# A change to a kernel

A Trainium2 kernel in raw Bass. Each change is traced through the code before it is run; then its result is given, and at the end why.

## The reference

~~~python
import numpy as np
import jax
import jax.numpy as jnp
def _softmax(x, axis=-1):
    return jax.nn.softmax(x, axis=axis)
def _gelu(x):
    return jax.nn.gelu(x, approximate=True)
def _silu(x):
    return jax.nn.silu(x)
def _sigmoid(x):
    return jax.nn.sigmoid(x)
def _layernorm(x, axis=-1, eps=1e-05):
    m = jnp.mean(x, axis=axis, keepdims=True)
    v = jnp.var(x, axis=axis, keepdims=True)
    return (x - m) / jnp.sqrt(v + eps)
def _scatter_add(tgt, idx, src, axis=0):
    return tgt.at[idx].add(src)
def _segment_sum(src, seg, n):
    return jax.ops.segment_sum(src, seg, n)
kernel_name = 'mk_adj_preln_d1_adj_r2_474416'
def setup_inputs(seed: int=0):
    np.random.seed(seed)
    _w = jnp.asarray
    def _rec_inputs():
        import jax
        import jax.numpy as jnp
        _gk = jax.random.key(seed)
        x = -9.806e-05 + 1 * jax.random.normal(jax.random.fold_in(_gk, 1), (4096, 64), jnp.float32)
        _a = jax.random.bernoulli(jax.random.fold_in(_gk, 2), 0.00390625, (4096, 4096))
        _af = _a.astype(jnp.float32)
        adj = _af
        return (x, adj)
    x, adj = _rec_inputs()
    def _L0_gnn_setup():
        import jax, jax.numpy as jnp
        import numpy as np
        N, D_IN, D_OUT = (4096, 64, 64)
        MAX_NEIGH = 100
        DECAY = 0.5
        key = jax.random.key(seed)
        k1, k2, k3, k4 = jax.random.split(key, 4)
        stdv = 1.0 / np.sqrt(D_OUT)
        inputs = {'input': jax.random.normal(k1, (N, D_IN), dtype=jnp.float32), 'adj': jax.random.randint(k2, (N, N), 0, 2).astype(jnp.float32), 'weight': jax.random.uniform(k3, (D_IN, D_OUT), minval=-stdv, maxval=stdv, dtype=jnp.float32), 'bias': jax.random.uniform(k4, (D_OUT,), minval=-stdv, maxval=stdv, dtype=jnp.float32)}
        return inputs
    _L0_gnn_all = _L0_gnn_setup()
    _L0_gnn_in = {k: v for k, v in _L0_gnn_all.items() if k in ('weight', 'bias')}
    del _L0_gnn_all
    return {'x': x, 'adj': adj, 'L0_gnn_weight': _L0_gnn_in['weight'], 'L0_gnn_bias': _L0_gnn_in['bias']}
def reference(x, adj, L0_gnn_weight, L0_gnn_bias):
    import jax
    import jax.numpy as jnp
    def _L0_gnn_ref(input, adj, weight, bias):
        import jax, jax.numpy as jnp
        import numpy as np
        N, D_IN, D_OUT = (4096, 64, 64)
        MAX_NEIGH = 100
        DECAY = 0.5
        support = input @ weight
        mask = (adj != 0).astype(support.dtype)
        rank = jnp.cumsum(mask, axis=1)
        deg = rank[:, -1:]
        k = jnp.minimum(deg, float(MAX_NEIGH))
        pos = rank - (deg - k)
        w = mask * jnp.where(pos > 0, DECAY ** (k - pos), 0.0)
        out = w @ support + bias
        return out
    h = jnp.maximum(_layernorm(x, axis=-1), 0.0)
    x = x + _L0_gnn_ref(h, adj, L0_gnn_weight, L0_gnn_bias)
    return x
_drawn_inputs = setup_inputs
def setup_inputs(seed=0):
    import zlib
    import numpy as np
    out = dict(_drawn_inputs(seed))
    spreads = {}
    factors = {}
    for name, (base, spread) in spreads.items():
        noise = np.random.default_rng([zlib.crc32(name.encode()), seed]).standard_normal(out[name].shape)
        drawn = base * np.exp(spread * noise) if base else spread * noise
        out[name] = jnp.asarray(drawn.astype(out[name].dtype))
    for name, factor in factors.items():
        out[name] = (out[name] * factor).astype(out[name].dtype)
    return out
~~~

## The kernel

This version passes the check below.

~~~python
import concourse.bass as bass
from concourse import mybir
from contextlib import ExitStack
def gnn_decay_kernel(nc, x, adj, weight, bias, out):
    fp32 = mybir.dt.float32
    bf16 = mybir.dt.bfloat16
    fp8 = mybir.dt.float8e5
    i16 = mybir.dt.int16
    u16 = mybir.dt.uint16
    u8 = mybir.dt.uint8
    ALU = mybir.AluOpType
    ACT = mybir.ActivationFunctionType
    AX = mybir.AxisListType
    N, D = x.shape
    P = 128
    T = N // P
    NT = N // P
    K = 2
    H = 2
    BEATS = T // H
    NU = NT // K
    LAG = BEATS // 2
    LOADS = 6
    RING = 4
    ACCS = 3
    CHAINS = 2
    MAX_NEIGH = 100
    STEP = 128.0
    OWN = 128 * STEP
    MARK = 4
    MARK_AS_FP8 = 2.0 ** -14
    SCALE = 2.0 ** (127 - MAX_NEIGH)
    EPS = 1e-5
    Q = T // 4
    adj_t = adj.rearrange("(q n) j -> n q j", n=NT)
    out_p = out.rearrange("(q m k) d -> m q k d", m=NU, k=K)
    ctx = ExitStack()
    with ctx:
        def sb(name, shape, dt):
            return ctx.enter_context(nc.sbuf_tensor(name, shape, dt))
        def pb(name, shape, dt):
            return ctx.enter_context(nc.psum_tensor(name, shape, dt))
        def sem(name):
            return ctx.enter_context(nc.semaphore(name))
        adj_f = sb("adj_f", [P, LOADS, N], fp32)
        masks = sb("masks", [P, RING, K, N], u8)
        part1 = sb("part1", [P, K * P * H, 4], u16)
        part2 = sb("part2", [P, K * P * H, 2], u16)
        part3 = sb("part3", [P, K * P * H], u16)
        sums = sb("sums", [P, RING, K, P, H], bf16)
        totals_t = sb("totals_t", [P, 2, K, P], bf16)
        w_t = sb("w_t", [P, CHAINS, 2, K * H * P], bf16)
        support = sb("support", [P, T, 3, D], bf16)
        bias_b = sb("bias_b", [P, D], fp32)
        sum_a = sb("sum_a", [P, K, D], fp32)
        sum_b = sb("sum_b", [P, K, D], fp32)
        x_sb = sb("x_sb", [P, T, D], fp32)
        cen = sb("cen", [P, T, D], fp32)
        h_t = sb("h_t", [P, T // 2, P], fp32)
        sq = sb("sq", [P, T, D], fp32)
        scaled = sq
        rest = sb("rest", [P, T, D], fp32)
        row_sum, mean, sq_sum, var_eps, std, rough, newton_a, newton_b, newton_c, rstd = (
            sb(n, [P, T], fp32) for n in ("row_sum", "mean", "sq_sum", "var_eps", "std", "rough", "newton_a",
                                          "newton_b", "newton_c", "rstd"))
        warm = sb("warm", [P, 1], fp32)
        w2 = sb("w2", [P, P], fp32)
        ident_f = sb("ident_f", [P, P], fp32)
        ident = sb("ident", [P, P], bf16)
        diag_own = sb("diag_own", [P, P], bf16)
        diag_past = sb("diag_past", [P, P], bf16)
        diag_sum = sb("diag_sum", [P, P], bf16)
        behind = sb("behind", [P, P], bf16)
        chain = [pb(f"chain{c}", [P, 512], fp32) for c in range(CHAINS)]
        acc = [pb(f"acc{a}", [P, 512], fp32) for a in range(ACCS)]
        tot = pb("tot", [P, 512], fp32)
        turned = [pb(f"turned{b}", [P, 512], fp32) for b in range(2)]
        x_loaded = [sem(f"x_loaded{f}") for f in range(2)]
        bias_loaded = sem("bias_loaded")
        weight_loaded = sem("weight_loaded")
        adj_loaded = [sem(f"adj_loaded{k}") for k in range(LOADS)]
        zeroed = sem("zeroed")
        w2_zeroed = sem("w2_zeroed")
        consts_ready = sem("consts_ready")
        sum_ready = [sem(f"sum_ready{f}") for f in range(2)]
        mean_ready = [sem(f"mean_ready{f}") for f in range(2)]
        cen_ready = [sem(f"cen_ready{f}") for f in range(2)]
        sq_ready = [sem(f"sq_ready{f}") for f in range(2)]
        sq_sum_ready = [sem(f"sq_sum_ready{f}") for f in range(2)]
        ln_step = [sem(f"ln_step{f}") for f in range(2)]
        std_ready = [sem(f"std_ready{f}") for f in range(2)]
        h_turned = sem("h_turned")
        h_t_ready = sem("h_t_ready")
        support_ps_ready = sem("support_ps_ready")
        scaled_ready = sem("scaled_ready")
        high_ready = sem("high_ready")
        rest_ready = sem("rest_ready")
        middle_ready = sem("middle_ready")
        low_ready = sem("low_ready")
        xb_ready = sem("xb_ready")
        mask_ready = sem("mask_ready")
        halved = sem("halved")
        sums_ready = sem("sums_ready")
        totals_turned = sem("totals_turned")
        totals_t_ready = sem("totals_t_ready")
        chain_ready = [sem(f"chain_ready{c}") for c in range(CHAINS)]
        w_ready = [sem(f"w_ready{c}") for c in range(CHAINS)]
        acc_ready = sem("acc_ready")
        low_added = sem("low_added")
        middle_added = sem("middle_added")
        rows_done = sem("rows_done")
        stored = sem("stored")
        def part_of(tensor, f):
            return tensor[:, :, :].rearrange("p (h e t) d -> p e h t d", h=2, e=2)[:, 1 - f]
        def per_row(tensor, f):
            return tensor[:, :].rearrange("p (h e t) -> p e h t", h=2, e=2)[:, 1 - f]
        def spread(tensor, f):
            return per_row(tensor, f).unsqueeze(3).to_broadcast([P, 2, Q, D])
        def beats_until(u):
            return BEATS * (u // CHAINS)
        block = ctx.enter_context(nc.Block())
        @block.sync
        def _(sp):
            xv = x.rearrange("(p h e t) d -> p e h t d", h=2, e=2, t=Q)
            for f in range(2):
                sp.dma_start(part_of(x_sb, f), xv[:, 1 - f]).then_inc(x_loaded[f], 16)
            for n in range(NT):
                if n >= LOADS:
                    sp.wait_ge(mask_ready, n - LOADS + 1)
                sp.dma_start(adj_f[:, n % LOADS, :], adj_t[n]).then_inc(adj_loaded[n % LOADS], 16)
            for u in range(NU):
                sp.wait_ge(rows_done, u + 1)
                sp.dma_start(out_p[u], x_sb[:, K * u:K * u + K, :]).then_inc(stored, 16)
            sp.wait_ge(stored, 16 * NU)
        @block.gpsimd
        def _(pool):
            nc.gpsimd.memset(warm[:, :], 1.0).then_inc(w2_zeroed, 1)
            nc.gpsimd.memset(w2[:, :], 0.0).then_inc(w2_zeroed, 1)
            for m in (ident_f, ident, diag_own, diag_past, diag_sum):
                nc.gpsimd.memset(m[:, :], 0.0).then_inc(zeroed, 1)
            nc.gpsimd.memset(behind[:, :], -STEP / MARK).then_inc(zeroed, 1)
            pool.wait_ge(zeroed, 6)
            for m, value in ((ident_f, 1.0), (ident, 1.0), (diag_own, OWN / MARK_AS_FP8),
                             (diag_past, -(OWN + STEP) / MARK_AS_FP8), (diag_sum, -STEP / MARK)):
                nc.gpsimd.affine_select(out=m[:, :], in_=m[:, :], compare_op=ALU.not_equal, fill=value, base=0,
                                        pattern=[[-1, P]], channel_multiplier=1).then_inc(consts_ready, 1)
            nc.gpsimd.affine_select(out=behind[:, :], in_=behind[:, :], compare_op=ALU.is_gt, fill=0.0, base=0,
                                    pattern=[[-1, P]], channel_multiplier=1).then_inc(consts_ready, 1)
            pool.wait_ge(mean_ready[1], 1)
            nc.gpsimd.tensor_tensor(part_of(cen, 1), part_of(x_sb, 1), spread(mean, 1),
                                    ALU.subtract).then_inc(cen_ready[1], 1)
            pool.wait_ge(bias_loaded, 16)
            pool.wait_ge(cen_ready[0], 1)
            pool.wait_ge(cen_ready[1], 1)
            nc.gpsimd.tensor_tensor(x_sb[:, :, :], x_sb[:, :, :],
                                    bias_b[:, :].unsqueeze(1).to_broadcast([P, NT, D]),
                                    ALU.add).then_inc(xb_ready, 1)
        @block.scalar
        def _(act):
            act.wait_ge(w2_zeroed, 2)
            act.dma_start(w2[0:D, 0:D], weight).then_inc(weight_loaded, 16)
            act.dma_start(w2[D:2 * D, D:2 * D], weight).then_inc(weight_loaded, 16)
            act.dma_start(bias_b[:, :], bias.rearrange("(a d) -> a d", a=1).to_broadcast([P, D]))\
               .then_inc(bias_loaded, 16)
            nc.scalar.activation(warm[:, :], warm[:, :], ACT.Sqrt)
            def square(f):
                act.wait_ge(cen_ready[f], 1)
                nc.scalar.activation(part_of(sq, f), part_of(cen, f), ACT.Square).then_inc(sq_ready[f], 1)
            def root(f):
                act.wait_ge(ln_step[f], 1)
                nc.scalar.activation(per_row(std, f), per_row(var_eps, f), ACT.Sqrt).then_inc(std_ready[f], 1)
            def turn_h(f, b):
                act.wait_ge(h_turned, 2 * f + 2 - b)
                at = 8 * b + 4 * (1 - f)
                nc.scalar.activation(h_t[:, at:at + 4, :], turned[b][:, :].rearrange("p (a b) -> p a b", a=4),
                                     ACT.Relu).then_inc(h_t_ready, 1)
            def high_part(f):
                act.wait_ge(scaled_ready, 2 * f + 2)
                nc.scalar.activation(part_of(support[:, :, 0, :], f), part_of(scaled, f),
                                     ACT.Copy).then_inc(high_ready, 1)
            def middle_part(f):
                act.wait_ge(rest_ready, f + 1)
                nc.scalar.activation(part_of(support[:, :, 1, :], f), part_of(rest, f),
                                     ACT.Copy).then_inc(middle_ready, 1)
            def turn_out(u):
                act.wait_ge(totals_turned, u + 1)
                b = u % 2
                nc.scalar.activation(totals_t[:, b, :, :],
                                     tot[:, b * K * P:(b + 1) * K * P].rearrange("p (k i) -> p k i", k=K),
                                     ACT.Copy).then_inc(totals_t_ready, 1)
            def weigh(u, s):
                c = u % CHAINS
                act.wait_ge(chain_ready[c], beats_until(u) + s + 1)
                nc.scalar.activation(w_t[:, c, s % 2, :].bitcast(i16), chain[c][:, :], ACT.Relu,
                                     bias=MAX_NEIGH * STEP - OWN).then_inc(w_ready[c], 1)
            square(0)
            turn_h(0, 1)
            turn_h(0, 0)
            root(0)
            high_part(0)
            middle_part(0)
            turn_out(0)
            square(1)
            for g in range(LAG * NU + LAG):
                if g == 1:
                    turn_h(1, 1)
                if g == 2:
                    turn_h(1, 0)
                    root(1)
                if g == 3:
                    high_part(1)
                if g == 4:
                    middle_part(1)
                if g % LAG == LAG - 1 and g // LAG + 1 < NU:
                    turn_out(g // LAG + 1)
                for u in (g // LAG - 1, g // LAG):
                    if 0 <= u < NU:
                        weigh(u, g - LAG * u)
        @block.vector
        def _(dve):
            def mask(n):
                u, k = n // K, n % K
                dve.wait_ge(adj_loaded[n % LOADS], 16 * (n // LOADS + 1))
                if u >= RING and k == 0:
                    dve.wait_ge(chain_ready[u % CHAINS], beats_until(u - RING) + BEATS)
                nc.vector.tensor_scalar(masks[:, u % RING, k, :], adj_f[:, n % LOADS, :], 0.0, float(MARK),
                                        ALU.not_equal, ALU.mult).then_inc(mask_ready, 1)
            def halve(u, l):
                halves = masks[:, u % RING, :, :].rearrange("q k n -> q (k n)").bitcast(u16)\
                    .rearrange("q (c t) -> q c t", t=Q)
                if l == 0:
                    dve.wait_ge(mask_ready, K * (u + 1))
                    nc.vector.tensor_tensor(part1[:, :, :], halves[:, :, 0:4], halves[:, :, 4:8],
                                            ALU.add).then_inc(halved, 1)
                if l == 1:
                    dve.wait_ge(halved, 3 * u + 1)
                    nc.vector.tensor_tensor(part2[:, :, :], part1[:, :, 0:2], part1[:, :, 2:4],
                                            ALU.add).then_inc(halved, 1)
                if l == 2:
                    dve.wait_ge(halved, 3 * u + 2)
                    nc.vector.tensor_tensor(part3[:, :], part2[:, :, 0], part2[:, :, 1],
                                            ALU.add).then_inc(halved, 1)
                if l == 3:
                    dve.wait_ge(halved, 3 * u + 3)
                    if u >= RING:
                        dve.wait_ge(chain_ready[u % CHAINS], beats_until(u - RING) + 1)
                    both = part3[:, :].bitcast(u8).rearrange("q (c e) -> q c e", e=2)
                    nc.vector.tensor_tensor(sums[:, u % RING, :, :, :].rearrange("q k p h -> q (k p h)"),
                                            both[:, :, 0], both[:, :, 1], ALU.add).then_inc(sums_ready, 1)
            def combine(u, part):
                ps = acc[u % ACCS][:, 0:K * 3 * D].rearrange("q (k s d) -> q k s d", k=K, s=3)
                rows = x_sb[:, K * u:K * u + K, :]
                if part == 0:
                    dve.wait_ge(acc_ready, u + 1)
                    nc.vector.tensor_tensor(sum_a[:, :, :], ps[:, :, 2, :], rows, ALU.add).then_inc(low_added, 1)
                if part == 1:
                    dve.wait_ge(low_added, u + 1)
                    nc.vector.tensor_tensor(sum_b[:, :, :], ps[:, :, 1, :], sum_a[:, :, :],
                                            ALU.add).then_inc(middle_added, 1)
                if part == 2:
                    dve.wait_ge(middle_added, u + 1)
                    nc.vector.tensor_tensor(rows, ps[:, :, 0, :], sum_b[:, :, :], ALU.add).then_inc(rows_done, 1)
            def means(f):
                dve.wait_ge(x_loaded[f], 16)
                nc.vector.reduce_sum(per_row(row_sum, f), part_of(x_sb, f), AX.X).then_inc(sum_ready[f], 1)
                dve.wait_ge(sum_ready[f], 1)
                nc.vector.tensor_scalar(per_row(mean, f), per_row(row_sum, f), 1.0 / D, None,
                                        ALU.mult).then_inc(mean_ready[f], 1)
            def variance(f):
                dve.wait_ge(sq_ready[f], 1)
                nc.vector.reduce_sum(per_row(sq_sum, f), part_of(sq, f), AX.X).then_inc(sq_sum_ready[f], 1)
                dve.wait_ge(sq_sum_ready[f], 1)
                nc.vector.tensor_scalar(per_row(var_eps, f), per_row(sq_sum, f), 1.0 / D, EPS, ALU.mult,
                                        ALU.add).then_inc(ln_step[f], 1)
            def deviation(f):
                dve.wait_ge(std_ready[f], 1)
                nc.vector.reciprocal(per_row(rough, f), per_row(std, f)).then_inc(ln_step[f], 1)
                dve.wait_ge(ln_step[f], 2)
                nc.vector.tensor_tensor(per_row(newton_a, f), per_row(rough, f), per_row(rough, f),
                                        ALU.mult).then_inc(ln_step[f], 1)
                dve.wait_ge(ln_step[f], 3)
                nc.vector.tensor_tensor(per_row(newton_b, f), per_row(newton_a, f), per_row(var_eps, f),
                                        ALU.mult).then_inc(ln_step[f], 1)
                dve.wait_ge(ln_step[f], 4)
                nc.vector.tensor_scalar(per_row(newton_c, f), per_row(newton_b, f), -0.5 * SCALE, 1.5 * SCALE,
                                        ALU.mult, ALU.add).then_inc(ln_step[f], 1)
                dve.wait_ge(ln_step[f], 5)
                nc.vector.tensor_tensor(per_row(rstd, f), per_row(newton_c, f), per_row(rough, f),
                                        ALU.mult).then_inc(ln_step[f], 1)
            def scale(f):
                dve.wait_ge(ln_step[f], 6)
                for b in (1, 0):
                    dve.wait_ge(support_ps_ready, 2 * f + 2 - b)
                    ts = slice(T // 2 * b + Q * (1 - f), T // 2 * b + Q * (2 - f))
                    nc.vector.tensor_tensor(scaled[:, ts, :], acc[1 + b][:, :].rearrange("p (t d) -> p t d", d=D),
                                            rstd[:, ts].unsqueeze(2).to_broadcast([P, Q, D]),
                                            ALU.mult).then_inc(scaled_ready, 1)
            def rest_part(f):
                dve.wait_ge(high_ready, f + 1)
                nc.vector.tensor_tensor(part_of(rest, f), part_of(scaled, f), part_of(support[:, :, 0, :], f),
                                        ALU.subtract).then_inc(rest_ready, 1)
            def low_part(f):
                dve.wait_ge(middle_ready, f + 1)
                nc.vector.tensor_tensor(part_of(support[:, :, 2, :], f), part_of(rest, f),
                                        part_of(support[:, :, 1, :], f), ALU.subtract).then_inc(low_ready, 1)
            means(0)
            dve.wait_ge(mean_ready[0], 1)
            nc.vector.tensor_tensor(part_of(cen, 0), part_of(x_sb, 0), spread(mean, 0),
                                    ALU.subtract).then_inc(cen_ready[0], 1)
            means(1)
            mask(0)
            variance(0)
            deviation(0)
            scale(0)
            rest_part(0)
            mask(1)
            low_part(0)
            for l in range(4):
                halve(0, l)
            mask(2)
            variance(1)
            deviation(1)
            mask(3)
            scale(1)
            for l in range(4):
                halve(1, l)
                if l == 0:
                    rest_part(1)
                if l == 2:
                    low_part(1)
            dve.wait_ge(xb_ready, 1)
            for u in range(2, NU + 2):
                for k in range(K):
                    if u < NU:
                        mask(K * u + k)
                for l in range(4):
                    if u < NU:
                        halve(u, l)
                    if u >= 4 and l < 3:
                        combine(u - 4, l)
            for u in (NU - 2, NU - 1):
                for part in range(3):
                    combine(u, part)
        @block.tensor
        def _(pe):
            def turn_h(f, b):
                pe.wait_ge(cen_ready[f], 1)
                if f:
                    pe.wait_ge(h_t_ready, 2 - b)
                for q in range(4):
                    t = T // 2 * b + Q * (1 - f) + 2 * q
                    last = nc.tensor.transpose(turned[b][:, q * P:(q + 1) * P],
                                               cen[:, t:t + 2, :].rearrange("p t d -> p (t d)"), ident_f[:, :])
                last.then_inc(h_turned, 1)
            def make_support(f, b):
                pe.wait_ge(h_t_ready, 2 * f + 2 - b)
                if f:
                    pe.wait_ge(scaled_ready, 2)
                for q in range(4):
                    last = nc.tensor.matmul(acc[1 + b][:, q * P:(q + 1) * P], h_t[:, 8 * b + 4 * (1 - f) + q, :],
                                            w2[:, :], start=True, stop=True)
                last.then_inc(support_ps_ready, 1)
            def turn_totals(u):
                pe.wait_ge(sums_ready, u + 1)
                for k in range(K):
                    at = (u % 2 * K + k) * P
                    for h in range(H):
                        last = nc.tensor.matmul(tot[:, at:at + P], sums[:, u % RING, k, :, h], ident[:, :],
                                                start=(k == 0 and h == 0), stop=(h == H - 1), skip_group_check=True)
                last.then_inc(totals_turned, 1)
            def column(u, k, t):
                return masks[:, u % RING, k, :].bitcast(fp8).rearrange("q (p t) -> q p t", t=T)[:, :, t]
            def base(u):
                c, b = u % CHAINS, u % 2
                pe.wait_ge(totals_t_ready, u + 1)
                if u >= CHAINS:
                    pe.wait_ge(w_ready[c], beats_until(u))
                of = chain[c][:, :].rearrange("p (k h i) -> p h k i", k=K, h=H)
                for h in range(H):
                    nc.tensor.matmul(of[:, h], behind[:, :], totals_t[:, b, :, :],
                                     start=(h == 0), stop=False, skip_group_check=True)
                for k in range(K):
                    nc.tensor.matmul(of[:, 1, k], sums[:, u % RING, k, :, 1], diag_sum[:, :],
                                     start=False, stop=False, skip_group_check=True)
            def count(u, s):
                c = u % CHAINS
                if s == 0:
                    base(u)
                else:
                    pe.wait_ge(w_ready[c], beats_until(u) + s)
                for k in range(K):
                    for h in range(H):
                        t = T - 1 - BEATS * h - s
                        at = (k * H + h) * P
                        if s:
                            nc.tensor.matmul(chain[c][:, at:at + P], column(u, k, t + 1), diag_past[:, :],
                                             start=False, stop=False, skip_group_check=True)
                        last = nc.tensor.matmul(chain[c][:, at:at + P], column(u, k, t), diag_own[:, :],
                                                start=False, stop=True, skip_group_check=True)
                last.then_inc(chain_ready[c], 1)
            def product(u, s):
                c, a = u % CHAINS, u % ACCS
                if u == 0 and s % Q == 0:
                    pe.wait_ge(low_ready, s // Q + 1)
                if s == 0 and u >= ACCS:
                    pe.wait_ge(rows_done, u - ACCS + 1)
                if s == BEATS - 1:
                    pe.wait_ge(w_ready[c], beats_until(u) + BEATS)
                for k in range(K):
                    for h in range(H):
                        t = T - 1 - BEATS * h - s
                        at = (k * H + h) * P
                        last = nc.tensor.matmul(acc[a][:, k * 3 * D:(k + 1) * 3 * D], w_t[:, c, s % 2, at:at + P],
                                                support[:, t, :, :].rearrange("p s d -> p (s d)"),
                                                start=(s == 0 and k == 0 and h == 0),
                                                stop=(s == BEATS - 1 and h == H - 1), skip_group_check=True)
                if s == BEATS - 1:
                    last.then_inc(acc_ready, 1)
            pe.wait_ge(consts_ready, 6)
            turn_h(0, 1)
            turn_h(0, 0)
            pe.wait_ge(weight_loaded, 32)
            make_support(0, 1)
            make_support(0, 0)
            turn_totals(0)
            for g in range(LAG * NU + LAG + 1):
                if g == 1:
                    turn_h(1, 1)
                    turn_h(1, 0)
                if g == 3:
                    make_support(1, 1)
                    make_support(1, 0)
                if g % LAG == LAG - 2 and g // LAG + 1 < NU:
                    turn_totals(g // LAG + 1)
                for u in (g // LAG - 2, g // LAG - 1, g // LAG):
                    s = g - LAG * u
                    if 0 <= u < NU:
                        if s < BEATS:
                            count(u, s)
                        if 1 <= s <= BEATS:
                            product(u, s - 1)
_INS = ["x", "adj", "L0_gnn_weight", "L0_gnn_bias"]
def kernel(**inputs):
    import numpy as np
    import concourse.bacc as bacc
    from concourse import mybir as mb
    from concourse.bass_utils import run_bass_kernel_spmd
    nc = bacc.Bacc("TRN2", target_bir_lowering=False, num_devices=1)
    arrays, args = {}, []
    for name in _INS:
        a = np.ascontiguousarray(inputs[name])
        arrays[f"in_{name}"] = a
        args.append(nc.dram_tensor(f"in_{name}", a.shape, mb.dt.from_np(a.dtype), kind="ExternalInput").ap())
    shape = inputs["x"].shape
    args.append(nc.dram_tensor("out_0", shape, mb.dt.float32, kind="ExternalOutput").ap())
    gnn_decay_kernel(nc, *args)
    r = run_bass_kernel_spmd(nc, [arrays], core_ids=[0])
    return r.results[0]["out_0"]
~~~

## The check

Each version is built for the chip and then run in the instruction-level simulator with its race detector on. The run must end, and the outputs must be finite and agree with the reference within bounds. A version can fail by a data race, a semaphore race, a deadlock, NaN or inf, wrong values, a read of memory that it has not written, or a refusal by the build. The simulator fills memory that was never written with NaN and refuses most reads of bytes that still belong to an earlier tile.

## Change 1, to the kernel above

~~~diff
--- before.py
+++ after.py
@@ -4,10 +4,7 @@
 def gnn_decay_kernel(nc, x, adj, weight, bias, out):
     fp32 = mybir.dt.float32
     bf16 = mybir.dt.bfloat16
-    fp8 = mybir.dt.float8e5
     i16 = mybir.dt.int16
-    u16 = mybir.dt.uint16
-    u8 = mybir.dt.uint8
     ALU = mybir.AluOpType
     ACT = mybir.ActivationFunctionType
     AX = mybir.AxisListType
@@ -20,15 +17,14 @@
     BEATS = T // H
     NU = NT // K
     LAG = BEATS // 2
-    LOADS = 6
-    RING = 4
+    LOADS = 4
+    RING = 3
     ACCS = 3
     CHAINS = 2
     MAX_NEIGH = 100
     STEP = 128.0
     OWN = 128 * STEP
-    MARK = 4
-    MARK_AS_FP8 = 2.0 ** -14
+    MARK = OWN
     SCALE = 2.0 ** (127 - MAX_NEIGH)
     EPS = 1e-5
     Q = T // 4
@@ -43,10 +39,10 @@
         def sem(name):
             return ctx.enter_context(nc.semaphore(name))
         adj_f = sb("adj_f", [P, LOADS, N], fp32)
-        masks = sb("masks", [P, RING, K, N], u8)
-        part1 = sb("part1", [P, K * P * H, 4], u16)
-        part2 = sb("part2", [P, K * P * H, 2], u16)
-        part3 = sb("part3", [P, K * P * H], u16)
+        masks = sb("masks", [P, RING, K, N], bf16)
+        part1 = sb("part1", [P, K * P * H, 8], bf16)
+        part2 = sb("part2", [P, K * P * H, 4], bf16)
+        part3 = sb("part3", [P, K * P * H, 2], bf16)
         sums = sb("sums", [P, RING, K, P, H], bf16)
         totals_t = sb("totals_t", [P, 2, K, P], bf16)
         w_t = sb("w_t", [P, CHAINS, 2, K * H * P], bf16)
@@ -140,8 +136,8 @@
                 nc.gpsimd.memset(m[:, :], 0.0).then_inc(zeroed, 1)
             nc.gpsimd.memset(behind[:, :], -STEP / MARK).then_inc(zeroed, 1)
             pool.wait_ge(zeroed, 6)
-            for m, value in ((ident_f, 1.0), (ident, 1.0), (diag_own, OWN / MARK_AS_FP8),
-                             (diag_past, -(OWN + STEP) / MARK_AS_FP8), (diag_sum, -STEP / MARK)):
+            for m, value in ((ident_f, 1.0), (ident, 1.0), (diag_own, 1.0),
+                             (diag_past, -(OWN + STEP) / OWN), (diag_sum, -STEP / MARK)):
                 nc.gpsimd.affine_select(out=m[:, :], in_=m[:, :], compare_op=ALU.not_equal, fill=value, base=0,
                                         pattern=[[-1, P]], channel_multiplier=1).then_inc(consts_ready, 1)
             nc.gpsimd.affine_select(out=behind[:, :], in_=behind[:, :], compare_op=ALU.is_gt, fill=0.0, base=0,
@@ -222,31 +218,30 @@
                 u, k = n // K, n % K
                 dve.wait_ge(adj_loaded[n % LOADS], 16 * (n // LOADS + 1))
                 if u >= RING and k == 0:
-                    dve.wait_ge(chain_ready[u % CHAINS], beats_until(u - RING) + BEATS)
+                    dve.wait_ge(chain_ready[(u - RING) % CHAINS], beats_until(u - RING) + BEATS)
                 nc.vector.tensor_scalar(masks[:, u % RING, k, :], adj_f[:, n % LOADS, :], 0.0, float(MARK),
                                         ALU.not_equal, ALU.mult).then_inc(mask_ready, 1)
             def halve(u, l):
-                halves = masks[:, u % RING, :, :].rearrange("q k n -> q (k n)").bitcast(u16)\
-                    .rearrange("q (c t) -> q c t", t=Q)
+                halves = masks[:, u % RING, :, :].rearrange("q k n -> q (k n)")\
+                    .rearrange("q (c t) -> q c t", t=BEATS)
                 if l == 0:
                     dve.wait_ge(mask_ready, K * (u + 1))
-                    nc.vector.tensor_tensor(part1[:, :, :], halves[:, :, 0:4], halves[:, :, 4:8],
+                    nc.vector.tensor_tensor(part1[:, :, :], halves[:, :, 0:8], halves[:, :, 8:16],
                                             ALU.add).then_inc(halved, 1)
                 if l == 1:
                     dve.wait_ge(halved, 3 * u + 1)
-                    nc.vector.tensor_tensor(part2[:, :, :], part1[:, :, 0:2], part1[:, :, 2:4],
+                    nc.vector.tensor_tensor(part2[:, :, :], part1[:, :, 0:4], part1[:, :, 4:8],
                                             ALU.add).then_inc(halved, 1)
                 if l == 2:
                     dve.wait_ge(halved, 3 * u + 2)
-                    nc.vector.tensor_tensor(part3[:, :], part2[:, :, 0], part2[:, :, 1],
+                    nc.vector.tensor_tensor(part3[:, :, :], part2[:, :, 0:2], part2[:, :, 2:4],
                                             ALU.add).then_inc(halved, 1)
                 if l == 3:
                     dve.wait_ge(halved, 3 * u + 3)
                     if u >= RING:
-                        dve.wait_ge(chain_ready[u % CHAINS], beats_until(u - RING) + 1)
-                    both = part3[:, :].bitcast(u8).rearrange("q (c e) -> q c e", e=2)
+                        dve.wait_ge(chain_ready[(u - RING) % CHAINS], beats_until(u - RING) + 1)
                     nc.vector.tensor_tensor(sums[:, u % RING, :, :, :].rearrange("q k p h -> q (k p h)"),
-                                            both[:, :, 0], both[:, :, 1], ALU.add).then_inc(sums_ready, 1)
+                                            part3[:, :, 0], part3[:, :, 1], ALU.add).then_inc(sums_ready, 1)
             def combine(u, part):
                 ps = acc[u % ACCS][:, 0:K * 3 * D].rearrange("q (k s d) -> q k s d", k=K, s=3)
                 rows = x_sb[:, K * u:K * u + K, :]
@@ -369,7 +364,7 @@
                                                 start=(k == 0 and h == 0), stop=(h == H - 1), skip_group_check=True)
                 last.then_inc(totals_turned, 1)
             def column(u, k, t):
-                return masks[:, u % RING, k, :].bitcast(fp8).rearrange("q (p t) -> q p t", t=T)[:, :, t]
+                return masks[:, u % RING, k, :].rearrange("q (p t) -> q p t", t=T)[:, :, t]
             def base(u):
                 c, b = u % CHAINS, u % 2
                 pe.wait_ge(totals_t_ready, u + 1)
~~~

### Trace

1. The diff, in order.
   - The names `fp8`, `u16` and `u8` go.
   - `LOADS` 6→4 touches `adj_f` and `adj_loaded[]`. `RING` 4→3 touches the slots of `masks` and `sums`.
   - `MARK` 4→`OWN` = 16384, and `MARK_AS_FP8` goes.
   - `masks` becomes bf16. `part1`, `part2` and `part3` become bf16 with last dims 8, 4 and 2.
   - The fills of `diag_own` and `diag_past` change. `behind` and `diag_sum` change through `MARK`.
   - `mask` and `halve(…, 3)` wait on `chain_ready[(u - RING) % CHAINS]`.
   - `halve` adds bf16 groups of 16 columns. `column` loses its bitcast.

2. Names. The old users of `u8` were `masks` and `both`; those of `u16` were the parts and `halves`; that of `fp8` was `column`. All are rewritten. `MARK_AS_FP8` was used only in the two fills, both rewritten. `MARK = OWN` stands below `OWN = 128 * STEP`, so it is defined. Nothing dangles.

3. Space per partition. `adj_f` shrinks 98304→65536. `masks` goes 4·2·4096 = 32768 → 3·2·4096·2 = 49152. The parts go 7168 → 8192+4096+2048 = 14336. `sums` goes 4096→3072. The net is −32768+16384+7168−1024 = −10240 bytes, so the total shrinks. PSUM is unchanged at 2+3+1+2 = 8 banks.

4. Does the group layout still match `sums`? The flat index of `masks[q, slot]` is k·4096 + p·32 + 16h + t. With `t=BEATS` = 16 the group index is c = 256k + 2p + h, and K·P·H = 512 groups. `"q k p h -> q (k p h)"` gives the same c. The adds take 0:8 with 8:16, then 0:4 with 4:8, then 0:2 with 2:4, then 0 with 1, so all 16 columns are summed once. Shapes are [128,512,8], [128,512,4], [128,512,2] and [128,512] on both inputs and the output.

5. Is bf16 exact here? A mask is 0 or 16384 = 2^14. A partial sum is m·2^14 with m ≤ 16, which needs at most 5 significant bits. `tot` adds two halves, m ≤ 32, in fp32, and `totals_t` stores m·2^14 in bf16 exactly. The adds are elementwise `tensor_tensor` instructions, so no reduction accumulates in low precision.

6. Do the matmul constants give the old products? `behind` and `diag_sum` are −128/16384 = −2^-7, exact in bf16. Times m·2^14 this is −128m, as before with −32 times 4m. `diag_own` is 1.0·16384 = 16384 = OWN; before it was 2^28·2^-14 = 16384. `diag_past` is −16512/16384 = −(1 + 2^-7), which uses exactly the eight significant bits of bf16. Times 16384 it is −16512 = −(OWN+STEP). The largest chain magnitude is about 4096·128 plus OWN, all multiples of 128, exact in fp32. `weigh` then sees the same numbers and writes the same int16 bits.

7. Operand legality. `column` is a bf16 [128,128] view of `masks` with a step of T = 32 elements. It starts at a multiple of 2 bytes. Partitions come from dim 0. The Trainium skill's tensor engine page lists a weight column step up to 1024 elements for the fast load, so 32 is in range. Both matmul operands are now bf16. `tensor_scalar` writes bf16 to SBUF from fp32, 4096 elements per partition. These are ordinary forms.

8. Load ring. SP issues loads 0 to 3 at once. For n = 4 it waits `mask_ready >= 1`, so `mask(0)` has read slot 0. For n = 31 it waits for 28, so mask 27, the former user of slot 3, is done. `mask(n)` waits for `16 * (n // LOADS + 1)`: n = 4 wants 32 on `adj_loaded[0]`, n = 31 wants 128 on `adj_loaded[3]`, which gets 8 loads. Can two DMAs in flight share a semaphore? Load n is issued after mask n−4, which itself waited for the full count of load n−4, so only one is in flight. DVE takes masks 0 to 3 with no further load, so the first trips do not stall.

9. Mask ring at RING = 3. Slot u%3 was last used by v = u−3.
   - u = 3: v = 0, waits for `chain_ready[0]` ≥ 0+16. Count(0,15) gives the 16th increment.
   - u = 4: v = 1, waits for `chain_ready[1]` ≥ 16.
   - u = 5: v = 2, waits for `chain_ready[0]` ≥ 16·1+16 = 32, which unit 2's last beat supplies.
   - u = 15: v = 12, waits for `chain_ready[0]` ≥ 96+16 = 112. The even units 0 to 12 are seven, and 7·16 = 112.

   The parity now follows v, which matters because 3 is odd. All increments come from PE's matmuls, which the tensor engine page says complete in program order, so each value has one meaning. Every PE read of `masks` of v is in `count(v, s)`, at or before the 16th increment. The other reader is `halve(v, 0)` on DVE. Its successor waits for `halved` ≥ 3v+1, which orders it before mask(u).

10. `sums` ring. Readers of slot v%3 are `turn_totals(v)`, issued at g = 8v−2, and the `diag_sum` matmuls in `base(v)` at g = 8v. Both precede the last matmul of `count(v, 0)`, which carries the increment to `beats_until(v) + 1`. `halve(v+3, 3)` waits for that value on v's chain. The slot is safe.

11. Does the shorter ring close a cycle? DVE at mask(u) waits for count(u−3,15), at g = 8(u−3)+15 = 8u−9. Up to there PE needs these.
    - `turn_totals(v)` with 8v−2 ≤ 8u−9 gives v ≤ u−1. It waits for `sums_ready` ≥ u, and halve(u−1,3) stands in DVE's previous trip.
    - `product(v, 0)` with 8v+1 ≤ 8u−9 gives v ≤ u−2. It waits for `rows_done` ≥ u−4. DVE's trip u−1 held combine(u−5), which makes exactly u−4. This has no slack but holds.
    - `totals_t_ready` and `w_ready` come from ScalarE, whose `turn_out` depends only on the PE turns just covered.

    First case, u = 3: PE must reach g = 15. It needs `turn_totals(2)` at g = 14, fed by halve(2,3) in trip 2. It also needs `low_ready` ≥ 2 for product(0,8), fed by `low_part(1)` before the loop. No rows are required, since u < ACCS.

12. DVE combine in trip u: combine(u−4,0) waits for product(u−4,15) at g = 8u−16. By then PE has wanted at most product(u−3,0), thus `rows_done` ≥ u−5, already met, and `turn_totals(u−2)`, also met. The last trip of masks, u = 15, waits for g = 111. Product(13,0) at g = 105 wants `rows_done` ≥ 11, and combine(10) in trip 14 supplies it. The cycle question closes.

13. The part buffers. halve(u+1,0) overwrites `part1` after halve(u,1) was waited for through `halved` ≥ 3u+2. `part2` is covered by 3u+3. halve(u+1,2) overwrites `part3` after halve(u,3) read it. In between DVE waits for `halved` 3(u+1)+1 and +2, raised by later instructions of its own strict FIFO queue, with halve(u,3) ahead of them. No buffer is read before it is written: each part is filled fully in the step before.

14. Weighing. Arithmetic is exact and equal to the old values, space shrinks, and the changed waits name the right chain. The riskiest new access is the write of `masks[:, u % RING]` with an odd ring over two chains, closed by `chain_ready[(u - RING) % CHAINS], beats_until(u - RING) + BEATS`. One liveness without slack is `rows_done` ≥ u−4 at mask(u), met by combine(u−5). The forecast is that the version passes.

Verdict before the run: it passes the check (chance of passing: 93 in 100).

### Result

The version passed the check. It also gave the right result on a Trainium2 chip.

## Why change 1 passed

A near version deadlocked:

~~~text
DeadlockException: Deadlock detected!
simulate(): machine quiescent with 57 timeline(s) still parked — deadlock:
  core 0 I-1656: parked on SemWait { wait: SyncWait { sync_type: semaphore, id: 136, ant_name: Some("sums_ready"), wait_mode: sem_ge_imm, wait_value: Some(4), wait_reg: None }, receive_overhead_ns: 29 }
  core 0 I-1675: parked on Devic
~~~

From that version to this one:

~~~diff
--- before.py
+++ after.py
@@ -219,5 +219,5 @@
                 dve.wait_ge(adj_loaded[n % LOADS], 16 * (n // LOADS + 1))
                 if u >= RING and k == 0:
-                    dve.wait_ge(chain_ready[u % CHAINS], beats_until(u - RING) + BEATS)
+                    dve.wait_ge(chain_ready[(u - RING) % CHAINS], beats_until(u - RING) + BEATS)
                 nc.vector.tensor_scalar(masks[:, u % RING, k, :], adj_f[:, n % LOADS, :], 0.0, float(MARK),
                                         ALU.not_equal, ALU.mult).then_inc(mask_ready, 1)
@@ -240,5 +240,5 @@
                     dve.wait_ge(halved, 3 * u + 3)
                     if u >= RING:
-                        dve.wait_ge(chain_ready[u % CHAINS], beats_until(u - RING) + 1)
+                        dve.wait_ge(chain_ready[(u - RING) % CHAINS], beats_until(u - RING) + 1)
                     nc.vector.tensor_tensor(sums[:, u % RING, :, :, :].rearrange("q k p h -> q (k p h)"),
                                             part3[:, :, 0], part3[:, :, 1], ALU.add).then_inc(sums_ready, 1)
~~~

The place most easily broken is the slot guard in `mask(u)`. With `RING` at 3 and `CHAINS` at 2, unit u and the slot's former unit u-3 use different chains. `chain_ready[(u - RING) % CHAINS], beats_until(u - RING) + BEATS` names the former unit's chain.

At u = 3 it waits for 16 on chain 0, reached by `count(0, 15)` at g = 15. The latest unit whose sums PE needs for that is unit 2, in `turn_totals(2)` at g = 14, so `sums_ready` 3, which DVE has already given.

The near version waited on `chain_ready[u % CHAINS]`, chain 1, for 16. That comes from `count(1, 15)` at g = 23. PE first meets `turn_totals(3)` at g = 22, which waits for `sums_ready` 4. Only `halve(3, 3)` raises that, and it stands behind the blocked `mask(6)` on DVE. The message shows this `sums_ready` wait with value 4; the DVE side is cut off, so that half is likely, from the code.

In the kernel before the change `RING` was 4, so u and u-4 had the same parity and `u % CHAINS` named the right chain. The `halve` index is corrected too. With only `mask` corrected, `mask` already waits for the former unit's sixteenth increment, so no cycle from that line is seen (not run). The deciding rule comes from the code; the near version's message confirms it. The passing version also gave the right result on a chip.

The trace in hindsight. The forecast was right. Step 9 decided it: the parity follows v = u-3, with thresholds 16, 16, 32 and 112 at u = 3, 4, 5 and 15, all of which recount. Step 11 closed the other half: PE reaches g = 8u-9 needing `sums_ready` u and `rows_done` u-4, and combine(u-5) supplies the latter. Step 3's net of -10240 bytes also recounts. The runs settle the liveness without slack in step 11 and the strided bf16 weights of step 7; they agree with the bf16 constants of steps 5 and 6, whose exactness rests on the arithmetic there, since the check compares within bounds. Step 13's `part3` reuse leans on DVE's in-order queue; the race detector raised nothing there.

To carry over. When a ring depth changes so that it is no longer a multiple of the number of semaphores that units alternate over, check that each slot guard indexes the semaphore of the slot's former unit, and trace the first reuse for a cycle.
